# A change to a kernel

A Trainium2 kernel in raw Bass. Each change is traced through the code before it is run; then its result is given, and at the end why.

## The kernel

This version passes the check below. Parts that the changes do not touch are left out, as marked.

~~~python
from contextlib import ExitStack
import numpy as np
import concourse.bass as bass
from concourse import mybir
F32 = mybir.dt.float32
I32 = mybir.dt.int32
U32 = mybir.dt.uint32
BF16 = mybir.dt.bfloat16
F32R = mybir.dt.float32r
ALU = mybir.AluOpType
ACT = mybir.ActivationFunctionType
AX = mybir.AxisListType.X
P = 128
NB = 16
NT = 32
PHASES = (0, 7)
NEG = -1e30
TW = 11036
# ... lines 19 to 23 left out
L0F = [("gk", 16), ("gb", 16), ("w1", 1024), ("w3", 1024), ("w2", 2048), ("sw1", 128),
# ... lines 25 to 27 left out
SM = [("wlat", 96), ("wq96", 512), ("wk96", 512), ("wv96", 128), ("wproj", 512), ("bproj", 1),
# ... lines 29 to 37 left out
def width(spec):
    return sum(w for _, w in spec)
class Chain:
    def __init__(self, sem):
        self.sem, self.n = sem, 0
    def then(self, inst):
        inst.then_inc(self.sem, 1)
        self.n += 1
        return self.n
# ... lines 47 to 51 left out
        self.sem, self.base = sem, base
    def __call__(self, v):
        return self.sem, self.base + v
def past(e, sig, v):
    if v > 0:
        e.wait_ge(sig.sem, sig.base + v)
def done(inst, sig, when=True):
    if when:
        inst.then_inc(sig.sem, 1)
class Region:
    def __init__(self, ap, width_):
        self.ap, self.w, self.at = ap, width_, 0
    def get(self, n):
        a = self.at
        self.at += n
        assert self.at <= self.w, (self.at, self.w)
        return self.ap[:, a:a + n]
    def many(self, n, w):
        return [self.get(w) for _ in range(n)]
def views(tile, spec, at=0):
# ... lines 72 to 78 left out
def sems(k, kind, **totals):
    out = {}
    for n, total in totals.items():
        key = f"{kind}_{n}"
        if key not in k.counted:
            k.counted[key] = [k.ctx.enter_context(k.nc.semaphore(key)), 0]
        sem, base = k.counted[key]
        out[n] = Sig(sem, base)
        k.counted[key][1] = base + total
    return out
def setup(nc, ctx, dram, out):
# ... lines 90 to 92 left out
    sem = lambda n: ctx.enter_context(nc.semaphore(n))
    one = lambda n: Sig(sem(n), 0)
    k.cd, k.cp, k.ca, k.cq = (Chain(sem(f"s_{n}")) for n in ("dve", "pe", "act", "pool"))
# ... lines 96 to 100 left out
    k.X = sb("X", 4096)
    k.HT = sb("HT", 4096)
    k.W1 = sb("W1", width(L1F))
    k.W2 = sb("W2", width(L2F))
    k.W3 = sb("W3", width(SM))
    k.C_tile = sb("C", width(CONST))
    k.C = views(k.C_tile, CONST)
    k.modT = sb("modT", 4 * 96)
    k.gbbc = sb("gbbc", 2048)
    k.MV = sb("MV", 64)
    k.rs = sb("rs", 64)
    k.T = sb("T", TW)
    k.QK = ctx.enter_context(nc.sbuf_tensor("QK", [P, 5120], F32R))
    k.st6 = sb("st6", 24)
    k.s_aggr, k.s_h, k.s_turned, k.s_xn = one("s_aggr"), one("s_h"), one("s_turned"), one("s_xn")
# ... lines 116 to 119 left out
    k.bank = [ctx.enter_context(nc.psum_tensor(f"ps{i}", [P, 512], F32)) for i in range(8)]
# ... lines 121 to 124 left out
def transpose(k, e, out, in_):
    return e.transpose(out, in_, k.C["ident"])
def stats(k, e, i):
    n = k.n_stats
    k.n_stats += 1
    st = k.st6[:, 6 * (n % 4):6 * (n % 4) + 6]
    past(e, k.s_aggr, n - 3)
    k.cd.then(e.bn_stats(st, k.X[:, i * 128:(i + 1) * 128]))
    k.cd.hold(e)
    e.bn_aggr(k.MV[:, 2 * i:2 * i + 2], st).then_inc(k.s_aggr.sem, 1)
# ... lines 135 to 138 left out
    r.at = width(MODS)
# ... lines 140 to 175 left out
    c.then(e.scalar_tensor_tensor(out=b, in0=g, scalar=-1.0, in1=g, op0=ALU.mult, op1=ALU.max))
# ... lines 177 to 185 left out
    region.at = n
    g.col = k.modT[:, 96 * l + 80:96 * l + 96]
    return g
def gate_rows_dve(k, g, e, *ends):
# ... lines 190 to 192 left out
    for h in range(4):
        past(e, k.s_row, 4 * g.no + h - 1)
        e.tensor_tensor(g.scr[h % 2].rearrange("p (b d) -> p b d", b=4),
                        k.C["ident"].unsqueeze(1).broadcast_to([P, 4, 128]),
                        g.col[:, 4 * h:4 * h + 4].unsqueeze(2).broadcast_to([P, 4, 128]),
                        ALU.mult).then_inc(k.s_diag.sem, 1)
def gate_rows_pe(k, g, e):
    for h in range(4):
        e.wait_ge(*k.s_diag(4 * g.no + h + 1))
        past(e, k.s_rows, 4 * g.no + h - 1)
        e.matmul(k.bank[7 - h % 2][:, :], k.C["ones"], g.scr[h % 2], start=True, stop=True).then_inc(k.s_row.sem, 1)
def gate_rows_act(k, g, e):
    for h in range(4):
        e.wait_ge(*k.s_row(4 * g.no + h + 1))
        e.activation(k.gbbc[:, 512 * h:512 * h + 512], k.bank[7 - h % 2][:, :], ACT.Copy).then_inc(k.s_rows.sem, 1)
def layernorm_plan(k, l, sub, no, region):
    n = K()
    n.no, n.s_c = no, 96 * l + 48 * sub
    n.var = k.MV[:, :].rearrange("p (t c) -> p t c", c=2)[:, :, 1]
    n.mean = k.MV[:, :].rearrange("p (t c) -> p t c", c=2)[:, :, 0]
    n.rstd, n.v1 = k.rs[:, 0:32], k.rs[:, 32:64]
    n0 = region.at
    n.xn = region.many(8, 128)
    region.at = n0
    return n
def layernorm_dve(k, n, e, *ends):
    e.wait_ge(*k.s_aggr(32 * (n.no + 1)))
    for s, v in ends:
        e.wait_ge(s, v)
    e.tensor_scalar(n.v1, n.var, 1e-5, None, ALU.add).then_inc(k.s_var.sem, 1)
    e.wait_ge(*k.s_std(n.no + 1))
    k.cd.then(e.reciprocal(n.rstd, n.v1))
    k.cd.hold(e)
    for i in range(NT):
        if i > 7:
            e.wait_ge(*k.s_turned(32 * n.no + i - 7))
        e.tensor_scalar(n.xn[i % 8], k.X[:, i * 128:(i + 1) * 128], n.mean[:, i:i + 1], n.rstd[:, i:i + 1],
                        ALU.subtract, ALU.mult).then_inc(k.s_xn.sem, 1)
def layernorm_pe(k, n, e):
    for i in range(NT):
        c, j = divmod(i, 4)
        e.wait_ge(*k.s_xn(32 * n.no + i + 1))
        if c > 3:
            e.wait_ge(*k.s_h(16 * n.no + 2 * (c - 3)))
        transpose(k, e, k.bank[c % 4][:, 128 * j:128 * j + 128], n.xn[i % 8]).then_inc(k.s_turned.sem, 1)
def layernorm_act(k, n, e):
    e.wait_ge(*k.s_var(n.no + 1))
    e.activation(n.v1, n.v1, ACT.Sqrt, bias=0.0, scale=1.0).then_inc(k.s_std.sem, 1)
    for b in range(NB):
        c = b // 2
        e.wait_ge(*k.s_turned(32 * n.no + 4 * c + 4))
        e.activation(k.HT[:, b * 256:(b + 1) * 256], k.bank[c % 4][:, (b % 2) * 256:(b % 2) * 256 + 256], ACT.Identity,
                     scale=k.modT[:, n.s_c + 16 + b:n.s_c + 17 + b],
                     bias=k.modT[:, n.s_c + b:n.s_c + b + 1]).then_inc(k.s_h.sem, 1)
def attention_plan(k, l, no, w, t_w):
    a = K()
# ... lines 249 to 507 stand in the diff
    e.wait_ge(*a.t_w)
# ... lines 509 to 519 stand in the diff
    a.l, a.no, a.causal, a.w, a.t_w = l, no, causal, w, t_w
    a.scale = 8 ** -0.5
    a.slots = 4 * NB
    a.w1 = 128 if causal else 256
    a.qT, a.kT = ([k.QK[:, 512 * i + 2560 * j:512 * i + 2560 * j + 512] for i in range(5)] for j in range(2))
    R, G = Region(k.T, TW), Region(k.gbbc, 2048)
    a.PT = R.many(2, 2048)
    a.oT, a.va = R.many(2, 1024), R.many(2, 1024)
    a.whole, a.mb, a.junk = R.many(2, 512), R.many(2, 256), [k.W2[:, 384 * i:384 * i + 384] for i in range(2)]
    a.mx, a.rin = R.many(2, 32), R.many(2, 16)
    a.pick, a.hb = R.get(256).bitcast(BF16), R.get(16).bitcast(BF16)
    a.wo, a.msel, a.rows = R.get(128), R.get(4), [R.many(2, 32) for _ in range(2)]
    a.bga = R.get(16)
    a.mT = [R.get(128).bitcast(BF16) for _ in range(2)]
    a.oN, a.oc, a.yT, a.lats = G.many(2, 256), G.many(2, 256), G.many(2, 256), G.many(2, 256)
    a.far, a.near, a.side = k.bank[0:4], k.bank[4:6], k.bank[6:8]
    a.uses = {}
    for step in heads_steps(a):
        if step[0] not in ("far", "near0", "near1", "mb", "warm"):
            a.uses[step] = len(a.uses)
    n = len(a.uses)
    a.s = sems(k, "h", side=n, free0=(n + 1) // 2, free1=n // 2, far=4 * a.slots, near=4 * a.slots, max=4 * a.slots,
               exp=4 * a.slots, kept=a.slots, high=0 if causal else 4 * NB, low=4 * NB, mb=NB, ready=5)
    return a
def heads_steps(a):
    misc = {0: (("q0", 8), ("k0", 8)), 1: (("out", -9), ("nat0", -5), ("nat1", -5)),
            2: (("mt", 2), ("q1", 6), ("k1", 6)), 3: (("x", -11), ("v", 1), ("back", -7), ("lat", 9))}
    yield "wo", 0
    for s in range(-9, a.slots + 8):
        if 0 <= s < a.slots:
            yield "far", s
        if s == -3:
            yield "warm", 0
        if s % 4 == 2 and 0 <= s + 2 < a.slots:
            yield "mb", (s + 2) // 4
        if 0 <= s + 6 < a.slots:
            yield "near0", s + 6
        if 0 <= s - 1 < a.slots:
            yield "pv", s - 1
        if 0 <= s + 6 < a.slots:
            yield "near1", s + 6
        for step, ahead in misc[s % 4]:
            n = (s + ahead) // 4
            if 0 <= n < NB and (step != "lat" or a.causal):
# ... lines 564 to 566 left out
def heads_part(a, n):
    return a.qT[n // 2 % 5], a.kT[n // 2 % 5]
def heads_room(a, e, step, n):
    u = a.uses[step, n]
    past(e, a.s["free1" if u % 2 else "free0"], u // 2)
    return a.side[u % 2]
def heads_filled(a, e, step, n):
    u = a.uses[step, n]
    e.wait_ge(*a.s["side"](u + 1))
# ... lines 576 to 579 left out
def heads_pe(k, a, e):
    s, w = a.s, a.w
    e.wait_ge(*a.t_w)
    for step, n in heads_steps(a):
# ... lines 584 to 588 left out
        elif step == "far":
# ... lines 590 to 594 left out
            for kt in range(2):
                q0 = 256 - a.w1 if kt else 0
# ... lines 597 to 606 left out
        elif step in ("near0", "near1"):
# ... lines 608 to 619 left out
        elif step == "pv":
            b, c = divmod(n, 4)
            o, pt, v = heads_room(a, e, step, n), a.PT[n % 2], a.va[b % 2]
# ... lines 623 to 627 left out
            for kt in range(2):
                q0 = 256 - a.w1 if kt else 0
# ... lines 630 to 634 left out
        elif step in ("lat", "q0", "q1", "k0", "k1", "v"):
# ... lines 636 to 639 left out
            else:
                e.wait_ge(*k.s_h(16 * a.no + n + 1))
            o = heads_room(a, e, step, n)
            if step == "lat":
                e.matmul(o[0:96, 0:256], w["wlat"], x, start=True, stop=True).then_inc(s["side"].sem, 1)
            elif step == "v":
                wv = w["wv96"][0:96, :] if a.causal else w["v3"]
# ... lines 647 to 661 left out
        elif step in ("nat0", "nat1"):
            qt = int(step[3])
# ... lines 664 to 668 left out
        elif step == "back":
            o = heads_room(a, e, step, n)
            for qt in range(2):
                e.wait_ge(*heads_taken(a, f"nat{qt}", n))
# ... lines 673 to 682 left out
        elif step == "out":
# ... lines 684 to 686 left out
            e.matmul(o[:, 0:256], a.wo, a.oc[n % 2], start=True, stop=True).then_inc(s["side"].sem, 1)
# ... lines 688 to 693 left out
def heads_dve(k, a, e):
    s, w, c_ = a.s, a.w, k.cd
    filled = lambda step, n: s["side"](a.uses[step, n] + 1)
    e.wait_ge(*k.s_h(16 * a.no + 16))
# ... lines 698 to 703 left out
    turned = k.C["ident"].rearrange("p (g c d) -> p c g d", g=2, c=2)
# ... lines 705 to 714 left out
    for step, n in heads_steps(a):
        if step in ("near0", "near1"):
            b, c = divmod(n, 4)
            mx = a.mx[b % 2].rearrange("p (q g c) -> p q g c", q=2, g=4)
            for p in range(2):
                g = 2 * int(step[4]) + p
                e.wait_ge(*s["near"](4 * n + g + 1))
                if a.causal:
# ... lines 723 to 725 left out
                    e.tensor_tensor_reduce(a.junk[p][:, 128:384], a.near[p][:, 128:384], k.C["mcaus"], 1.0, -3.0e38, ALU.add,
                                           ALU.max, mx[:, 1, g, c:c + 1]).then_inc(s["max"].sem, 1)
# ... lines 728 to 730 left out
        elif step in PARTS and not a.causal:
            j, m = int(step[1]), 4 * n + PARTS.index(step)
            past(e, s["low"], m - 1)
            o, free = heads_filled(a, e, step, n)
            bias = w[f"b{step[0]}3"][:, 2 * j:2 * j + 2].unsqueeze(2).broadcast_to([P, 2, 256])
            e.tensor_tensor(a.whole[m % 2].rearrange("p (c t) -> p c t", c=2), o[:, :].rearrange("p (c t) -> p c t", c=2),
                            bias, ALU.add).then_inc(free.sem, 1)
        elif step == "mb":
# ... lines 739 to 741 left out
            if n >= 2:
                e.wait_ge(*filled("mt", n - 2))
# ... lines 744 to 748 left out
        elif step == "pv":
            b, c = divmod(n, 4)
            if b >= 2:
                e.wait_ge(*filled("nat1", b - 2))
            o, free = heads_filled(a, e, step, n)
            e.tensor_copy(a.oT[b % 2][:, 256 * c:256 * c + 256], o[:, 0:256]).then_inc(free.sem, 1)
        elif step == "v":
            v4 = a.va[n % 2].rearrange("p (t h w) -> p t h w", t=2, h=16)
            if n >= 2:
                e.wait_ge(*filled("pv", 4 * n - 5))
            o, free = heads_filled(a, e, step, n)
            p4 = o[:, 0:256].rearrange("p (t h w) -> p t h w", t=2, h=16)
            for j in range(2):
                if a.causal:
                    done(e.tensor_copy(v4[:, j, :, 0:8], p4[:, j]), free, j == 1)
                else:
                    bv = w["bv3"].rearrange("p (h w) -> p h w", h=16)
                    done(e.tensor_tensor(v4[:, j, :, 0:8], p4[:, j], bv, ALU.add), free, j == 1)
        elif step in ("nat0", "nat1"):
            qt = int(step[3])
            o3 = a.oN[n % 2][:, 128 * qt:128 * qt + 128].rearrange("p (h w) -> p h w", w=8)
            if n >= 2:
                e.wait_ge(*filled("back", n - 2))
            o, free = heads_filled(a, e, step, n)
# ... lines 773 to 775 left out
            e.tensor_tensor(o3, n3[:, :, 0:8], a.rin[qt].unsqueeze(2).broadcast_to([P, 16, 8]),
                            ALU.mult).then_inc(free.sem, 1)
        elif step == "wo":
            o, free = heads_filled(a, e, step, n)
            e.tensor_copy(a.wo, o[:, 0:128]).then_inc(free.sem, 1)
        elif step == "x":
            x = k.X[:, n * 256:n * 256 + 256]
            o, free = heads_filled(a, e, step, n)
            e.tensor_tensor(x, x, o[:, 0:256], ALU.add).then_inc(free.sem, 1)
# ... lines 785 to 787 left out
def heads_act(k, a, e):
    s, w = a.s, a.w
    filled = lambda step, n: s["side"](a.uses[step, n] + 1)
    e.wait_ge(*k.s_h(16 * a.no + 16))
    e.wait_ge(*a.t_w)
    for step, n in heads_steps(a):
        if step == "far":
            if n >= 2:
                e.wait_ge(*filled("pv", n - 2))
            for g in range(4):
                e.wait_ge(*s["far"](4 * n + g + 1))
                e.activation(a.PT[n % 2][:, 512 * g:512 * g + 256 + a.w1], a.far[g][:, 0:256 + a.w1], ACT.Exp, bias=0.0,
                             scale=a.scale).then_inc(s["exp"].sem, 1)
        elif step == "lat":
            if n >= 2:
                e.wait_ge(*filled("v", n - 2))
            o, free = heads_filled(a, e, step, n)
            e.activation(a.lats[n % 2][0:96, :], o[0:96, 0:256], ACT.Copy, bias=0.0, scale=1.0).then_inc(free.sem, 1)
        elif step in PARTS:
# ... lines 807 to 809 left out
            sign, mask = k.C["split"][:, at:at + 1], k.C["split"][:, at + 1:at + 2]
            past(e, s["far"], 8 * (2 * n + j - 4))
            if a.causal:
                past(e, s["low"], m - 1)
                o, free = heads_filled(a, e, step, n)
                e.activation(a.whole[m % 2], o[:, :], ACT.Copy, bias=0.0, scale=mask)
                e.activation(dst, o[:, :], ACT.Copy, bias=0.0, scale=sign).then_inc(free.sem, 1)
            else:
                e.wait_ge(*heads_taken(a, step, n))
                e.activation(dst, a.whole[m % 2], ACT.Copy, bias=0.0, scale=sign)
                e.activation(a.whole[m % 2], a.whole[m % 2], ACT.Copy, bias=0.0, scale=mask).then_inc(s["high"].sem, 1)
        elif step == "mt":
            past(e, s["far"], 16 * (n - 1))
            o, free = heads_filled(a, e, step, n)
            e.activation(a.mT[n % 2], o[:, 0:256], ACT.Copy, bias=0.0, scale=1.0).then_inc(free.sem, 1)
        elif step == "out":
            if n >= 2:
                e.wait_ge(*filled("x", n - 2))
            if n == 0:
                e.wait_ge(*s["ready"](5))
            o, free = heads_filled(a, e, step, n)
            e.activation(a.yT[n % 2], o[:, 0:256], ACT.Identity, bias=a.bga[:, n:n + 1],
                         scale=k.modT[:, 96 * a.l + 32 + n:96 * a.l + 33 + n]).then_inc(free.sem, 1)
        elif step == "back":
            if n >= 2:
                e.wait_ge(*filled("out", n - 2))
            o, free = heads_filled(a, e, step, n)
            e.activation(a.oc[n % 2], o[:, 0:256], ACT.Copy, bias=0.0, scale=1.0).then_inc(free.sem, 1)
def heads_pool(k, a, e):
    s = a.s
    e.wait_ge(*k.s_h(16 * a.no + 16))
    e.wait_ge(*a.t_w)
    for i in range(2):
        k.cq.then(e.memset(a.va[i], 0.0))
        k.cq.hold(e)
        e.memset(a.va[i].rearrange("p (h w) -> p h w", w=32)[:, :, 8:9], 1.0).then_inc(s["ready"].sem, 1)
        e.memset(a.mb[i], 0.0).then_inc(s["ready"].sem, 1)
    for step, n in heads_steps(a):
        if step in PARTS:
# ... lines 849 to 883 left out
    r.at = n0
def gate_groups_act(k, f, e):
    e.wait_ge(*f.s["logits"](1))
    e.activation(f.g[0], k.bank[4][:, 0:512], ACT.Exp, bias=0.0, scale=-1.0).then_inc(f.s["gexp"].sem, 1)
def gate_groups_dve(k, f, q):
    c, l, w = k.cd, f.l, f.w
    s, m, g, gr, rk, wt, den, C = f.g
# ... lines 891 to 940 left out
    q.tensor_tensor(f.comb[:, :, 0:16], w3_, bc(den, 16), ALU.mult).then_inc(f.s["comb"].sem, 1)
def moe_plan(k, l, no, gate, t_w, r):
# ... lines 943 to 947 left out
    f.sg, f.h, f.acc, f.ym = r.many(3, 512), r.many(3, 512), r.many(2, 512), r.many(2, 512)
# ... lines 949 to 958 left out
    f.s = sems(k, "f", **totals)
# ... lines 960 to 963 left out
    for sem, v in f.ends:
# ... lines 965 to 1010 left out
def moe_act(k, f, e):
    s, w, l, E = f.s, f.w, f.l, f.E
    gate_groups_act(k, f, e)
    for sem, v in f.ends:
        e.wait_ge(sem, v)
    e.wait_ge(*s["comb"](1))
    for u in range(8 * E):
# ... lines 1018 to 1020 left out
        e.activation(f.sg[u % 3], k.bank[2 * (u % 2)][:, :], ACT.Silu,
                     bias=(w["b1"][:, x_e:x_e + 1] if l == 2 else 0.0), scale=1.0).then_inc(s["silu"].sem, 1)
def moe_dve(k, f, e):
    s, w, l, E, c_ = f.s, f.w, f.l, f.E, k.cd
    for sem, v in f.ends:
# ... lines 1026 to 1032 left out
    at = [None] * 4
    for u in range(8 * E + 1):
# ... lines 1035 to 1045 left out
        if u >= 1:
            d = u - 1
            B, x_e = divmod(d, E)
            A = f.acc[B % 2]
# ... lines 1050 to 1057 left out
            for q in range(2 if two else 1):
                for j in range(4):
# ... lines 1060 to 1065 left out
                    if two:
                        src = ys[j // 2][:, 256 * (j % 2) + 128 * q:256 * (j % 2) + 128 * q + 128]
# ... lines 1068 to 1114 left out
    f.sg, f.kk, f.t, f.cd, f.pr, f.thr, f.mx, f.need, f.c8, f.top = r.many(10, 8)
    f.two, f.run, f.dst, f.pre = r.many(4, 512)
# ... lines 1117 to 1123 left out
    f.sums, f.idx, f.wt = r.get(160), r.get(32), r.get(32)
    f.sil = r.many(3, 512)
    free = Region(k.W1[:, width(L3F):width(L1F)], width(L1F) - width(L3F))
# ... lines 1127 to 1156 left out
    for sem, v in f.ends:
# ... lines 1158 to 1181 left out
        one = f.is_lo[i % 8].rearrange("p (n e) -> p n e", e=8)
# ... lines 1183 to 1214 left out
    for sem, v in f.ends:
# ... lines 1216 to 1219 left out
                     scale=1.0).then_inc(s["taken"].sem, 1)
# ... lines 1221 to 1229 left out
    e.activation(f.E0, f.E0, ACT.Exp, bias=0.0, scale=1.0).then_inc(s["gexp"].sem, 1)
# ... lines 1231 to 1235 left out
        e.activation(f.xT[x % 2], k.bank[6 + x % 2][:, :], ACT.Copy, bias=0.0, scale=1.0).then_inc(s["taken"].sem, 1)
# ... lines 1237 to 1242 left out
    c_, s, banks = k.cd, f.s, (k.bank[5], k.bank[6])
    S, Y, A, E0 = f.S, f.Y, f.A, f.E0
    sg, kk, t, cd, pr, thr, mx, need, c8 = f.sg, f.kk, f.t, f.cd, f.pr, f.thr, f.mx, f.need, f.c8
    e_t = lambda ap: ap.rearrange("p (t e) -> p e t", e=8)
    over = lambda ap: ap.unsqueeze(1).broadcast_to([P, NT, 8])
    for sem, v in f.ends:
# ... lines 1249 to 1292 left out
    half = lambda ap: ap.rearrange("p (x c) -> p x c", x=2)
# ... lines 1294 to 1296 left out
    z, src, dst = 1, f.run, f.dst
# ... lines 1298 to 1302 left out
        src, dst = dst, src
# ... lines 1304 to 1308 left out
    first, among = f.pre[:, 0:256], f.pre[:, 256:512]
# ... lines 1310 to 1319 left out
    c_.then(q.scalar_tensor_tensor(out=Y, in0=Y, scalar=1.0, in1=B, op0=ALU.add, op1=ALU.mult))
# ... lines 1321 to 1331 left out
    at = lambda ap: ap.rearrange("p (t h e) -> p t h e", h=4, e=8)
# ... lines 1333 to 1348 left out
                        ALU.is_equal).then_inc(s["one"].sem, 1)
# ... lines 1350 to 1387 left out
    src = f.E0
# ... lines 1389 to 1431 left out
    f.bias, f.eighths = k.QK[0:16, 0:2048], k.QK[0:16, 2048:2176]
    r.at = n1
# ... lines 1434 to 1437 left out
    r.at = n1
    f.ET = [r.get(8192), f.w["ew"]]
    rw.at = 0
# ... lines 1441 to 1451 left out
    for sem, v in f.t_w:
        e.wait_ge(sem, v)
def soft_pe(k, f, e):
    s, w, bank = f.s1, f.w, k.bank
# ... lines 1456 to 1499 left out
    turn = bank[7]
# ... lines 1501 to 1542 left out
    s, w, bank, c_ = f.s1, f.w, k.bank, k.cd
    turn = bank[7]
# ... lines 1545 to 1564 left out
            e.reciprocal(f.small[4 + d % 2], f.small[2 + d % 2]).then_inc(s["inv"].sem, 1)
# ... lines 1566 to 1584 left out
    e.tensor_scalar(f.sd, mv2[:, :, 1], 1e-5, None, ALU.add).then_inc(s["stats"].sem, 1)
# ... lines 1586 to 1607 left out
            e.tensor_tensor(f.dl[n % 2], bank[n % 3][:, :], f.mb[B % 2], ALU.subtract).then_inc(s["shift"].sem, 1)
# ... lines 1609 to 1612 left out
            e.reciprocal(f.rc[b % 2][:, h], bank[3 + b % 2][:, h]).then_inc(s["inv"].sem, 1)
# ... lines 1614 to 1628 left out
    s, w, bank = f.s1, f.w, k.bank
# ... lines 1630 to 1641 left out
                e.activation(f.L[i % 2][:, 512 * j:512 * j + 512], bank[j][:, :], ACT.Copy).then_inc(s["taken"].sem, 1)
        if i >= 1:
            e.wait_ge(*s["shift"](i))
            e.activation(f.E[(i - 1) % 4], f.E[(i - 1) % 4], ACT.Exp).then_inc(s["exps"].sem, 1)
# ... lines 1646 to 1689 left out
                            bc(f.small[i % 2], 32), ALU.subtract).then_inc(s["shift"].sem, 1)
# ... lines 1691 to 1735 left out
    for sem, v in f.t_w:
        e.wait_ge(sem, v)
def filled(f, B, i):
    return f.s["proj"], 13 * B + i + 1
def taken(f, B, i):
    if i < MIX:
        return f.s["ra"], 7 * B + i + 1
    if i < TDA:
        return f.s["rd"], 6 * B + i - MIX + 1
    if i < GP:
        return f.s["ra"], 7 * B + i - TDA + 3
    return f.s["rd"], 6 * B + 6
# ... lines 1748 to 1759 left out
        for _ in f:
            pass
        for _ in p:
# ... lines 1763 to 1767 left out
        bk = k.bank[4 + u % 3]
# ... lines 1769 to 1861 left out
    bank = lambda i: k.bank[4 + (13 * B + i) % 3]
# ... lines 1863 to 1881 left out
    e.activation(d, d, ACT.Exp, scale=-1.0).then_inc(s["decay"].sem, 1)
# ... lines 1883 to 1928 left out
    w, s, c_ = f.w, f.s, k.cd
    x, dx = k.HT[:, 512 * B:512 * B + 512], f.dxa[B % 2]
    bank = lambda i: k.bank[4 + (13 * B + i) % 3]
# ... lines 1932 to 1953 left out
    s, c_ = f.s, k.cd
# ... lines 1955 to 1971 left out
        R, Kx = f.Rr[i % 2], f.Kr[i % 2]
# ... lines 1973 to 2013 left out
    s, w, c_ = f.s2, f.w, k.cd
# ... lines 2015 to 2056 left out
    e.memset(f.Pq, 1.0).then_inc(f.s["one"].sem, 1)
    e.memset(f.Qq, 1.0).then_inc(f.s["one"].sem, 1)
# ... lines 2059 to 2063 left out
        e.memset(t, 0.0).then_inc(f.s["zero"].sem, 1)
# ... lines 2065 to 2070 left out
        sm = views(k.W3, SM)
# ... lines 2072 to 2228 left out
    at = 0
# ... lines 2230 to 2250 left out
def _layouts(i):
    A = {n: np.asarray(v) for n, v in i.items()}
# ... lines 2253 to 2260 left out
    wk = A["L0_attn_Wk"].reshape(8, 64, 128)
    bk = A["L0_attn_bk"].reshape(8, 64)
# ... lines 2263 to 2285 left out
    col = lambda n: A[n].reshape(-1)
# ... lines 2287 to 2324 left out
~~~

## The check

Each version is built for the chip and then run in the instruction-level simulator with its race detector on. The run must end, and the outputs must be finite and agree with the reference within bounds. A version can fail by a data race, a semaphore race, a deadlock, NaN or inf, wrong values, a read of memory that it has not written, or a refusal by the build. The simulator fills memory that was never written with NaN and refuses most reads of bytes that still belong to an earlier tile. The race detector takes semaphore waits and drains, with what follows from them, as order. Queue order serves between TensorE's matmuls and transposes, except in the row-tile case below; on another engine it does not order a compute instruction's write after an earlier compute instruction's read, whatever the distance. It also counts as data races, when nothing orders them, two engines on one PSUM bank and 32-partition quadrant, reads included; two matmuls from different row tiles of one tiling mode into one bank and quadrant; and two Pool instructions in which different Q7 cores both read or both write the same 16 partitions, the cores being counted from each operand's start partition. A wait on an engine's compute instruction covers its earlier compute instructions. Most reads of SBUF or PSUM bytes last written under another tensor's name are refused, padding included.

## Change 1, to the kernel above

~~~diff
--- before.py
+++ after.py
@@ -249,259 +249,260 @@
     a.l, a.w, a.t_w, a.no = l, w, t_w, no
     a.nG, a.HG, a.d, a.CH = 8, 8, 64, 4
     a.scale = a.d ** -0.5
-    a.per = 2 * a.HG // 4
-    a.groups, a.units = NB * a.nG, NB * a.nG * a.per
-    R, G = Region(k.T, TW), Region(k.gbbc, 2048)
+    a.groups, a.units = NB * a.nG, 2 * NB * a.nG
+    R, G, W = Region(k.T, TW), Region(k.gbbc, 2048), Region(k.W3, width(SM))
     a.qT, a.kT = R.many(2, 1024), R.many(2, 256)
     a.nv = 3
     a.va = G.many(a.nv, 128)
-    a.Pr = R.many(3, 1024) + [G.get(1024)]
-    a.Sm = R.many(3, 1024)
-    a.PT = [k.W3[:, 1024 * i:1024 * i + 1024] for i in range(2)]
-    a.mxs, a.ngs, a.ess, a.dens, a.rins, a.tks = (R.many(4, 4) for _ in range(6))
+    a.Sm = R.many(2, 1536)
+    a.Pr = R.many(2, 1536) + [W.get(1536), k.W2[:, width(L0F):width(L0F) + 1536]]
+    a.PT = W.many(2, 1536)
+    a.mxs, a.ngs, a.ess, a.dens, a.rins, a.tks = (R.many(4, 8) for _ in range(6))
     a.oT = R.many(2, a.CH * 256)
     a.yT = G.get(256)
     a.nsink = R.get(64)
     b_ = k.bank
     a.Sb, a.Tb, a.Ob, a.side, a.acc = b_[0:3], b_[3:5], b_[5], b_[6], b_[7]
-    a.uses = {}
-    for step in attention_steps(a):
-        if step[0] in ("q0", "q1", "kv"):
-            a.uses[step] = len(a.uses)
-    u, tiles = a.units, attention_turns(a, a.units)
-    a.s = sems(k, "a", zero=a.nv, half=2 * u, masked=2 * u, shift=u, sshift=u, exps=u, sexp=u, inv=u, norm=u, turn=tiles,
-               even=(tiles + 1) // 2, odd=tiles // 2, values=u, o=u, side=len(a.uses), free=len(a.uses), out=a.groups,
-               y=NB, yread=NB, x=NB)
+    a.uses = {("q0", 0): 0, ("kv", 0): 1, ("q1", 0): 2}
+    for n in range(1, a.groups):
+        for part in ("q0", "kv", "q1"):
+            a.uses[part, n] = len(a.uses)
+    u = a.units
+    a.s = sems(k, "a", zero=a.nv, early=u, half=3 * u, masked=3 * u, shift=u, sshift=u, exps=u, sexp=u, inv=u, norm=2 * u, turn=3 * u,
+               even=2 * u, odd=u, values=u, o=u, side=len(a.uses), free=len(a.uses), out=a.groups, y=NB, yread=NB, x=NB)
     return a
-def attention_steps(a):
-    per, late = a.per, 5
-    before, after = {}, {}
-    for n in range(a.groups):
-        for p, part in enumerate(("q0", "q1", "kv")):
-            before.setdefault(max(0, n * per - 4 + p), []).append((part, n))
-        at = n * per + per - 1 + late
-        after.setdefault(at, []).append(("out", n))
-        if n % a.nG == a.nG - 1:
-            after.setdefault(at + 1, []).append(("x", n))
-    for i in range(a.units + late + 5):
-        first = [("scores", i)] if i < a.units else []
-        if 1 <= i < a.units + 1:
-            first.append(("weigh", i - 1))
-        if 3 <= i < a.units + 3:
-            first.append(("turn", i - 3))
-        yield from before.get(i, []) + first if i == 0 else first + before.get(i, [])
-        if i < a.units:
-            yield ("exps", i)
-        if 4 <= i < a.units + 4:
-            yield ("values", i - 4)
-        yield from after.get(i, [])
-def attention_place(a, i):
-    n, r = divmod(i, a.per)
-    qt, s4 = divmod(r, a.HG // 4)
-    return n, qt, s4, 1 + qt
-def attention_turns(a, i):
-    if i <= 0:
-        return 0
-    n, r = divmod(i, a.per)
-    return n * (a.per + a.per // 2) + r + max(0, r - a.per // 2)
+TURN_LAG = 3
+def attention_rounds(a):
+    for i in range(a.units + 6):
+        at = lambda lag: i - lag if 0 <= i - lag < a.units else None
+        n, odd = divmod(i, 2)
+        ahead = n + 1 if n + 1 < a.groups else None
+        done_ = n - 3 if 0 <= n - 3 < a.groups else None
+        yield i, at, odd, ahead, done_
 def attention_pe(k, a, e):
-    s, w, per = a.s, a.w, a.per
+    s, w = a.s, a.w
     h0 = 16 * a.no
-    turns = lambda i: attention_turns(a, i)
     taken = lambda step, n: a.uses[step, n] + 1
     e.wait_ge(*k.s_h(h0 + 16))
     e.wait_ge(*a.t_w)
-    for step, n in attention_steps(a):
-        if step in ("q0", "q1", "kv"):
-            b, g = divmod(n, a.nG)
-            x = k.HT[:, b * 256:(b + 1) * 256]
-            past(e, s["free"], a.uses[step, n])
-            e.wait_ge(*k.s_h(h0 + b + 1))
-            if step == "kv":
-                e.matmul(a.side[:, 0:256], w["wk"][:, 128 * g:128 * g + 128], x, start=True, stop=True)
-                for j in range(2):
-                    done(e.matmul(a.side[:, 256 + 64 * j:320 + 64 * j], x[:, 128 * j:128 * j + 128],
-                                  w["wv"][:, 64 * g:64 * g + 64], start=True, stop=True), s["side"], j == 1)
+    def project(step, n):
+        b, g = divmod(n, a.nG)
+        x = k.HT[:, b * 256:(b + 1) * 256]
+        past(e, s["free"], a.uses[step, n])
+        if step == "kv":
+            e.matmul(a.side[:, 0:256], w["wk"][:, 128 * g:128 * g + 128], x, start=True, stop=True)
+            for j in range(2):
+                done(e.matmul(a.side[:, 256 + 64 * j:320 + 64 * j], x[:, 128 * j:128 * j + 128],
+                              w["wv"][:, 64 * g:64 * g + 64], start=True, stop=True), s["side"], j == 1)
+        else:
+            j = int(step[1])
+            for c in range(2):
+                done(e.matmul(a.side[:, 256 * c:256 * c + 256],
+                              w["wq"][:, 512 * g + 128 * (2 * j + c):512 * g + 128 * (2 * j + c) + 128], x,
+                              start=True, stop=True), s["side"], c == 1)
+    def scores(i):
+        n, s4 = divmod(i, 2)
+        q, kt = a.qT[n % 2], a.kT[n % 2]
+        e.wait_ge(*s["free"](max(taken(f"q{s4}", n), taken("kv", n))))
+        past(e, s["masked"], 3 * i)
+        for p, qt, j, last in ((0, 0, 0, 0), (1, 1, 0, 0), (0, 0, 1, 0), (0, 1, 0, 0), (1, 1, 1, 1), (0, 1, 1, 1),
+                               (1, 0, 0, 0), (1, 0, 1, 1)):
+            r, c, w_ = slice(64 * p, 64 * p + 64), 2 * s4 + j, 256 if qt else 128
+            o = a.Sb[p][:, 256 * j:256 * j + 256] if qt else a.Sb[2][:, 256 * p + 128 * j:256 * p + 128 * j + 128]
+            if (p, qt, j) == (1, 0, 0):
+                e.wait_ge(*s["early"](i + 1))
+            m = e.matmul(o, q[r, 256 * c + 128 * qt:256 * c + 128 * qt + 128], kt[r, 0:w_], start=True, stop=True)
+            done(m, s["half"], last)
+            done(m, s["early"], (p, qt, j) == (0, 0, 1))
+    def turn(i):
+        pr = a.Pr[i % 4]
+        for c in range(3):
+            t = 3 * i + c
+            if c == 0:
+                e.wait_ge(*s["norm"](2 * i + 1))
+                past(e, s["odd"], i)
+            elif c == 1:
+                past(e, s["even"], 2 * i)
             else:
-                j = int(step[1])
-                for c in range(2):
-                    done(e.matmul(a.side[:, 256 * c:256 * c + 256],
-                                  w["wq"][:, 512 * g + 128 * (2 * j + c):512 * g + 128 * (2 * j + c) + 128], x,
-                                  start=True, stop=True), s["side"], c == 1)
-        elif step == "scores":
-            i = n
-            n, qt, s4, nk = attention_place(a, i)
-            q, kt, w_ = a.qT[n % 2], a.kT[n % 2], 128 * nk
-            e.wait_ge(*s["free"](max(taken(f"q{s4}", n), taken("kv", n))))
-            for j in range(2):
-                for p in range(2):
-                    half = 2 * i + p
-                    c, r = 2 * s4 + j, slice(64 * p, 64 * p + 64)
-                    if j == 0:
-                        past(e, s["masked"], half - 2)
-                    done(e.matmul(a.Sb[half % 3][:, w_ * j:w_ * j + w_], q[r, 256 * c + 128 * qt:256 * c + 128 * qt + 128],
-                                  kt[r, 0:w_], start=True, stop=True), s["half"], j == 1)
-        elif step == "turn":
-            i = n
-            n, qt, s4, nk = attention_place(a, i)
-            for c in range(nk):
-                t = turns(i) + c
-                bk = a.Tb[t % 2]
-                e.wait_ge(*s["norm"](i + 1))
-                past(e, s["odd"] if t % 2 else s["even"], t // 2)
-                for h in range(4):
-                    done(transpose(k, e, bk[:, 128 * h:128 * h + 128],
-                                   a.Pr[i % 4][:, 256 * h + 128 * c:256 * h + 128 * c + 128]), s["turn"], h == 3)
-        elif step == "values":
-            i = n
-            n, qt, s4, nk = attention_place(a, i)
-            v, pt = a.va[n % a.nv], a.PT[i % 2]
-            e.wait_ge(*s["free"](taken("kv", n)))
-            past(e, s["o"], i)
-            for c in range(nk):
-                t = turns(i) + c
-                e.wait_ge(*s["odd" if t % 2 else "even"](t // 2 + 1))
-                x = pt[:, 512 * c:512 * c + 512].rearrange("p (a r q) -> p r a q", a=2, r=2)
-                for r in range(2):
-                    done(e.matmul(a.Ob[64 * r:64 * r + 64, 0:256], v[:, 64 * c:64 * c + 64], x[:, r],
-                                  start=(c == 0), stop=(c == nk - 1)), s["values"], c == nk - 1 and r == 1)
-        elif step == "out":
+                e.wait_ge(*s["norm"](2 * i + 2))
+                past(e, s["even"], 2 * i + 1)
+            for h in range(4):
+                x = pr[:, 256 * h + 128 * c:256 * h + 128 * c + 128] if c < 2 else pr[:, 1024 + 128 * h:1152 + 128 * h]
+                done(transpose(k, e, a.Tb[t % 2][:, 128 * h:128 * h + 128], x), s["turn"], h == 3)
+    def values(i):
+        v, pt = a.va[i // 2 % a.nv], a.PT[i % 2]
+        past(e, s["o"], i)
+        for c in range(3):
+            e.wait_ge(*(s["odd"](i + 1) if c == 1 else s["even"](2 * i + (2 if c else 1))))
+            x = pt[:, 512 * c:512 * c + 512].rearrange("p (a r q) -> p r a q", a=2, r=2)
+            at, tile = (256, c) if c < 2 else (0, 0)
+            for r in range(2):
+                done(e.matmul(a.Ob[64 * r:64 * r + 64, at:at + 256], v[:, 64 * tile:64 * tile + 64], x[:, r],
+                              start=(c != 1), stop=(c != 0)), s["values"], c == 2 and r == 1)
+    for step in ("q0", "kv", "q1"):
+        project(step, 0)
+    for i, at, odd, ahead, n in attention_rounds(a):
+        if at(0) is not None:
+            scores(i)
+        if odd and ahead is not None:
+            project("kv", ahead)
+        if not odd and n is not None:
             b, g = divmod(n, a.nG)
             past(e, s["x"], b)
-            e.wait_ge(*s["o"]((n + 1) * per))
+            e.wait_ge(*s["o"](2 * n + 2))
             for c in range(a.CH):
                 done(e.matmul(a.acc[:, 0:256], w["wo"][:, (g * a.CH + c) * 128:(g * a.CH + c + 1) * 128],
                               a.oT[n % 2][:, 256 * c:256 * c + 256], start=(g == 0 and c == 0),
                               stop=(g == a.nG - 1 and c == a.CH - 1)), s["out"], c == a.CH - 1)
-        elif step == "x":
+        if at(TURN_LAG) is not None:
+            turn(at(TURN_LAG))
+        if ahead is not None:
+            project("q1" if odd else "q0", ahead)
+        if odd and n is not None and n % a.nG == a.nG - 1:
             e.wait_ge(*s["y"](n // a.nG + 1))
             for j in range(2):
                 done(transpose(k, e, a.acc[:, 128 * j:128 * j + 128], a.yT[:, 128 * j:128 * j + 128]), s["yread"], j == 1)
+        if at(TURN_LAG) is not None:
+            values(at(TURN_LAG))
 def attention_dve(k, a, e):
-    s, w, per, c_ = a.s, a.w, a.per, k.cd
-    turns = lambda i: attention_turns(a, i)
-    filled = lambda step, n: a.uses[step, n] + 1
+    s, w, c_ = a.s, a.w, k.cd
     e.wait_ge(*k.s_h(16 * a.no + 16))
     e.wait_ge(*a.t_w)
     c_.then(e.tensor_scalar(a.nsink, w["sink"], -1.0, None, ALU.mult))
     c_.hold(e)
     e.wait_ge(*s["zero"](a.nv))
-    for step, n in attention_steps(a):
-        if step == "scores":
-            i = n
-            n, qt, s4, nk = attention_place(a, i)
-            w_, g = 128 * nk, n % a.nG
-            mx, ng, tk = a.mxs[i % 4], a.ngs[i % 4], a.tks[i % 4]
+    def project(step, n):
+        g = n % a.nG
+        e.wait_ge(*s["side"](a.uses[step, n] + 1))
+        past(e, s["half"], 6 * (n - 1))
+        if step == "q1":
+            for c in range(2):
+                done(e.tensor_scalar(a.qT[n % 2][:, 512 + 256 * c:768 + 256 * c], a.side[:, 256 * c:256 * c + 256],
+                                     w["bq"][:, 4 * g + 2 + c:4 * g + 3 + c], None, ALU.add), s["free"], c == 1)
+        else:
+            e.tensor_scalar(a.kT[n % 2], a.side[:, 0:256], w["bk"][:, g:g + 1], None, ALU.add)
+            past(e, s["values"], 2 * (n + 1 - a.nv))
+            bv = w["bv"][:, 64 * g:64 * g + 64].unsqueeze(1).broadcast_to([P, 2, 64])
+            e.tensor_tensor(a.va[n % a.nv].rearrange("p (t w) -> p t w", t=2),
+                            a.side[:, 256:384].rearrange("p (t w) -> p t w", t=2), bv, ALU.add).then_inc(s["free"].sem, 1)
+    def mask(i, bank):
+        sm, mx = a.Sm[i % 2], a.mxs[i % 4]
+        e.wait_ge(*s["half"](3 * i + (1 if bank == 1 else 3)))
+        for x in range(4 if bank == 2 else 2):
+            h = x if bank == 2 else 2 * bank + x
+            if bank == 2:
+                o, src, m, col = sm[:, 1024 + 128 * h:1152 + 128 * h], a.Sb[2][:, 128 * x:128 * x + 128], \
+                    k.C["mwin"][:, 128:256], h
+            else:
+                o, src, m, col = sm[:, 256 * h:256 * h + 256], a.Sb[bank][:, 256 * x:256 * x + 256], k.C["mwin"], 4 + h
+            done(e.tensor_tensor_reduce(o, src, m, 1.0, -3.0e38, ALU.add, ALU.max, mx[:, col:col + 1]), s["masked"],
+                 x == (3 if bank == 2 else 1))
+    both = lambda ap: ap.rearrange("p (t h) -> p t h", t=2)
+    for step in ("kv", "q1"):
+        project(step, 0)
+    for i, at, odd, ahead, n in attention_rounds(a):
+        v = at(TURN_LAG + 1)
+        if v is not None:
+            m, s4 = divmod(v, 2)
+            e.wait_ge(*s["values"](v + 1))
+            past(e, s["out"], m - 1)
+            e.tensor_copy(a.oT[m % 2].rearrange("p (s a t q) -> p s t a q", s=2, a=2, t=2)[:, s4],
+                          a.Ob[:, :].rearrange("p (t a q) -> p t a q", t=2, a=2)).then_inc(s["o"].sem, 1)
+        if at(0) is not None:
+            past(e, s["exps"], i - 1)
             past(e, s["shift"], i - 3)
-            mask = k.C["mwin"] if nk == 2 else k.C["mwin"][:, 128:256]
-            sm = a.Sm[i % 3]
-            past(e, s["exps"], i - 2)
-            for p in range(2):
-                bk = a.Sb[(2 * i + p) % 3]
-                e.wait_ge(*s["half"](2 * i + p + 1))
-                for j in range(2):
-                    h = 2 * p + j
-                    done(e.tensor_tensor_reduce(sm[:, 256 * h:256 * h + w_], bk[:, j * w_:j * w_ + w_], mask, 1.0,
-                                                -3.0e38, ALU.add, ALU.max, mx[:, h:h + 1]), s["masked"], j == 1)
-            e.wait_ge(*s["masked"](2 * i + 2))
+            mask(i, 1)
+        if odd and ahead is not None:
+            project("kv", ahead)
+        t = at(TURN_LAG)
+        if t is not None:
+            e.wait_ge(*s["turn"](3 * t + 2))
+            past(e, s["values"], t - 1)
+            e.tensor_copy(a.PT[t % 2][:, 512:1024], a.Tb[(3 * t + 1) % 2][:, :]).then_inc(s["odd"].sem, 1)
+        if at(0) is not None:
+            mask(i, 0)
+            mask(i, 2)
+            ng, tk = a.ngs[i % 4], a.tks[i % 4]
+            q0 = 8 * (i // 2 % a.nG) + 4 * (i % 2)
+            over = lambda ap: ap[:, q0:q0 + 4].unsqueeze(1).broadcast_to([P, 2, 4])
+            e.wait_ge(*s["masked"](3 * i + 3))
             past(e, s["exps"], i - 3)
-            q0 = 8 * g + 4 * s4
-            e.scalar_tensor_tensor(out=ng, in0=mx, scalar=-a.scale, in1=a.nsink[:, q0:q0 + 4], op0=ALU.mult,
+            e.scalar_tensor_tensor(out=both(ng), in0=both(a.mxs[i % 4]), scalar=-a.scale, in1=over(a.nsink), op0=ALU.mult,
                                    op1=ALU.min).then_inc(s["shift"].sem, 1)
             e.wait_ge(*s["shift"](i + 1))
             past(e, s["sexp"], i - 3)
-            e.tensor_tensor(tk, ng, w["sink"][:, q0:q0 + 4], ALU.add).then_inc(s["sshift"].sem, 1)
-        elif step == "weigh":
-            i = n
-            den, rin = a.dens[i % 4], a.rins[i % 4]
-            e.wait_ge(*s["exps"](i + 1))
-            e.wait_ge(*s["sexp"](i + 1))
-            c_.then(e.tensor_tensor(den, den, a.ess[i % 4], ALU.add))
+            e.tensor_tensor(both(tk), both(ng), over(w["sink"]), ALU.add).then_inc(s["sshift"].sem, 1)
+        d = at(1)
+        if d is not None:
+            den, rin = a.dens[d % 4], a.rins[d % 4]
+            e.wait_ge(*s["exps"](d + 1))
+            e.wait_ge(*s["sexp"](d + 1))
+            c_.then(e.tensor_tensor(den, den, a.ess[d % 4], ALU.add))
             c_.hold(e)
-            past(e, s["norm"], i - 3)
+            past(e, s["norm"], 2 * (d - 3))
             e.reciprocal(rin, den).then_inc(s["inv"].sem, 1)
-        elif step == "turn":
-            i = n
-            n, qt, s4, nk = attention_place(a, i)
-            for c in range(nk):
-                t = turns(i) + c
-                if t % 2:
-                    e.wait_ge(*s["turn"](t + 1))
-                    past(e, s["values"], i - 1)
-                    e.tensor_copy(a.PT[i % 2][:, 512 * c:512 * c + 512], a.Tb[1][:, :]).then_inc(s["odd"].sem, 1)
-        elif step == "values":
-            i = n
-            n, qt, s4, nk = attention_place(a, i)
-            o3 = a.oT[n % 2].rearrange("p (c q) -> p c q", c=4)[:, :, 128 * qt:128 * qt + 128]
-            e.wait_ge(*s["values"](i + 1))
-            past(e, s["out"], n - 1)
-            e.tensor_copy(o3[:, 2 * s4:2 * s4 + 2, :],
-                          a.Ob[:, 0:256].rearrange("p (a q) -> p a q", a=2)).then_inc(s["o"].sem, 1)
-        elif step == "q1":
-            g = n % a.nG
-            e.wait_ge(*s["side"](filled(step, n)))
-            past(e, s["half"], 2 * per * (n - 1))
-            for c in range(2):
-                done(e.tensor_scalar(a.qT[n % 2][:, 512 + 256 * c:768 + 256 * c], a.side[:, 256 * c:256 * c + 256],
-                                     w["bq"][:, 4 * g + 2 + c:4 * g + 3 + c], None, ALU.add), s["free"], c == 1)
-        elif step == "kv":
-            g = n % a.nG
-            e.wait_ge(*s["side"](filled(step, n)))
-            past(e, s["half"], 2 * per * (n - 1))
-            e.tensor_scalar(a.kT[n % 2], a.side[:, 0:256], w["bk"][:, g:g + 1], None, ALU.add)
-            past(e, s["values"], per * (n + 1 - a.nv))
-            bv = w["bv"][:, 64 * g:64 * g + 64].unsqueeze(1).broadcast_to([P, 2, 64])
-            e.tensor_tensor(a.va[n % a.nv].rearrange("p (t w) -> p t w", t=2),
-                            a.side[:, 256:384].rearrange("p (t w) -> p t w", t=2), bv, ALU.add).then_inc(s["free"].sem, 1)
-        elif step == "out":
-            b, g = divmod(n, a.nG)
-            if g == a.nG - 1:
+        if odd and ahead is not None:
+            project("q1", ahead)
+        if n is not None and n % a.nG == a.nG - 1:
+            b = n // a.nG
+            if not odd:
                 ga = k.modT[:, 96 * a.l + 32 + b:96 * a.l + 33 + b]
                 e.wait_ge(*s["out"](n + 1))
                 past(e, s["yread"], b)
                 e.tensor_scalar(a.yT, a.acc[:, 0:256], w["bo"], ga, ALU.add, ALU.mult).then_inc(s["y"].sem, 1)
-        elif step == "x":
-            b = n // a.nG
-            x = k.X[:, b * 256:b * 256 + 256]
-            e.wait_ge(*s["yread"](b + 1))
-            e.tensor_tensor(x, x, a.acc[:, 0:256], ALU.add).then_inc(s["x"].sem, 1)
-            e.wait_ge(*s["x"](b + 1))
-            stats(k, e, 2 * b)
-            stats(k, e, 2 * b + 1)
+            else:
+                x = k.X[:, b * 256:b * 256 + 256]
+                e.wait_ge(*s["yread"](b + 1))
+                e.tensor_tensor(x, x, a.acc[:, 0:256], ALU.add).then_inc(s["x"].sem, 1)
+                e.wait_ge(*s["x"](b + 1))
+                stats(k, e, 2 * b)
+                stats(k, e, 2 * b + 1)
 def attention_act(k, a, e):
-    s, w, per = a.s, a.w, a.per
-    turns = lambda i: attention_turns(a, i)
+    s, w = a.s, a.w
     e.wait_ge(*k.s_h(16 * a.no + 16))
     e.wait_ge(*a.t_w)
-    for step, n in attention_steps(a):
-        if step == "exps":
-            i = n
-            w_, pr = 128 * attention_place(a, i)[3], a.Pr[i % 4]
-            e.wait_ge(*s["shift"](i + 1))
-            past(e, s["turn"], turns(i - 3))
-            past(e, s["inv"], i - 3)
-            for h in range(4):
-                done(e.activation(pr[:, 256 * h:256 * h + w_], a.Sm[i % 3][:, 256 * h:256 * h + w_], ACT.Exp,
-                                  bias=a.ngs[i % 4][:, h:h + 1], scale=a.scale,
-                                  accum_out=a.dens[i % 4][:, h:h + 1]), s["exps"], h == 3)
-            e.wait_ge(*s["sshift"](i + 1))
-            e.activation(a.ess[i % 4], a.tks[i % 4], ACT.Exp, bias=0.0, scale=1.0).then_inc(s["sexp"].sem, 1)
-        elif step == "turn":
-            i = n
-            for c in range(attention_place(a, i)[3]):
-                t = turns(i) + c
-                if t % 2 == 0:
-                    e.wait_ge(*s["turn"](t + 1))
-                    past(e, s["values"], i - 1)
-                    e.activation(a.PT[i % 2][:, 512 * c:512 * c + 512], a.Tb[0][:, :], ACT.Copy, bias=0.0,
-                                 scale=1.0).then_inc(s["even"].sem, 1)
-        elif step == "q0":
-            g = n % a.nG
-            e.wait_ge(*s["side"](a.uses[step, n] + 1))
-            past(e, s["half"], 2 * per * (n - 1))
-            for c in range(2):
-                done(e.activation(a.qT[n % 2][:, 256 * c:256 * c + 256], a.side[:, 256 * c:256 * c + 256], ACT.Identity,
-                                  bias=w["bq"][:, 4 * g + c:4 * g + c + 1], scale=1.0), s["free"], c == 1)
+    def project(n):
+        g = n % a.nG
+        e.wait_ge(*s["side"](a.uses["q0", n] + 1))
+        past(e, s["half"], 6 * (n - 1))
+        for c in range(2):
+            done(e.activation(a.qT[n % 2][:, 256 * c:256 * c + 256], a.side[:, 256 * c:256 * c + 256], ACT.Identity,
+                              bias=w["bq"][:, 4 * g + c:4 * g + c + 1], scale=1.0), s["free"], c == 1)
+    def weights(i, first, last):
+        for x in range(first, last):
+            c = 4 + x if x < 4 else x - 4
+            at, w_ = (256 * x, 256) if x < 4 else (1024 + 128 * (x - 4), 128)
+            done(e.activation(a.Pr[i % 4][:, at:at + w_], a.Sm[i % 2][:, at:at + w_], ACT.Exp,
+                              bias=a.ngs[i % 4][:, c:c + 1], scale=a.scale,
+                              accum_out=a.dens[i % 4][:, c:c + 1]), s["exps"], x == 7)
+    def turned(i, c):
+        e.wait_ge(*s["turn"](3 * i + c + 1))
+        if c == 0:
+            past(e, s["values"], i - 1)
+        e.activation(a.PT[i % 2][:, 512 * c:512 * c + 512], a.Tb[(3 * i + c) % 2][:, :], ACT.Copy, bias=0.0,
+                     scale=1.0).then_inc(s["even"].sem, 1)
+    project(0)
+    for i, at, odd, ahead, n in attention_rounds(a):
+        x, t = at(1), at(TURN_LAG)
+        if x is not None:
+            e.wait_ge(*s["shift"](x + 1))
+            past(e, s["turn"], 3 * (x - 3))
+            past(e, s["inv"], x - 3)
+            weights(x, 0, 2)
+        if t is not None:
+            turned(t, 0)
+        if x is not None:
+            weights(x, 2, 3)
+        if t is not None:
+            turned(t, 2)
+        if x is not None:
+            weights(x, 3, 5)
+        if not odd and ahead is not None:
+            project(ahead)
+        if x is not None:
+            weights(x, 5, 8)
+            e.wait_ge(*s["sshift"](x + 1))
+            e.activation(a.ess[x % 4], a.tks[x % 4], ACT.Exp, bias=0.0, scale=1.0).then_inc(s["sexp"].sem, 1)
 def attention_pool(k, a, e):
     s = a.s
     e.wait_ge(*k.s_h(16 * a.no + 16))
@@ -509,11 +510,11 @@
     for v in a.va:
         e.memset(v, 0.0).then_inc(s["zero"].sem, 1)
     for i in range(a.units):
-        w_ = 128 * attention_place(a, i)[3]
-        pr = a.Pr[i % 4].rearrange("p (h t) -> p h t", h=4)[:, :, 0:w_]
         e.wait_ge(*s["inv"](i + 1))
-        e.tensor_tensor(pr, pr, a.rins[i % 4].unsqueeze(2).broadcast_to([P, 4, w_]),
-                        ALU.mult).then_inc(s["norm"].sem, 1)
+        for at, w_, c in ((0, 256, 4), (1024, 128, 0)):
+            pr = a.Pr[i % 4][:, at:at + 4 * w_].rearrange("p (h t) -> p h t", h=4)
+            e.tensor_tensor(pr, pr, a.rins[i % 4][:, c:c + 4].unsqueeze(2).broadcast_to([P, 4, w_]),
+                            ALU.mult).then_inc(s["norm"].sem, 1)
 PARTS = ("q0", "k0", "q1", "k1")
 def heads_plan(k, l, no, causal, w, t_w):
     a = K()
~~~

### Trace

1. The diff in order.
- Plan: 256 units (NB 16 × 8 groups × 2), each holding both query tiles. `Sm` is 2×1536. `Pr` is two slots in T, one in W3 and one in W2's tail. `PT` is 2×1536 in W3. Statistics widen to 8 columns. `uses` and the totals change, and `early` is new.
- `attention_steps`, `attention_place` and `attention_turns` give way to `attention_rounds`.
- PE: `project`, `scores` on banks 0-2, `turn` on 3-4, `values` on 5, then out and x on 7.
- DVE: `project`, `mask`, the oT copy, the odd turn copy, shift, reciprocal, y and x.
- ACT: q0, weights in pieces, two turn copies.
- Pool: two multiplies per unit.

2. Space in T, in words: qT 2048, kT 512, Sm 3072, Pr 3072, statistics 6×4×8=192, oT 2048, nsink 64. The sum is 11008 against `TW = 11036`, 112 bytes per partition spare. gbbc takes 384+256 of 2048. W3 takes 4608 words, asserted against `width(SM)`, and W2 takes 1536 after L0F. The rest of those specs, and the DMAs into W2 and W3, are left out, so neither width nor reload order can be formed from print.

3. Do two row tiles meet in one bank? p=0 reads partitions 0-63 and p=1 reads 64-127. Bank 0 gets only p=0 and bank 1 only p=1. Bank 2 gets both. There, (0,0,0) and (0,0,1) come first, the latter incrementing `early`, and (1,0,0) waits `early(i+1)`. The next unit's p=0 write follows `past(masked, 3*i)`, met only after DVE waited `half(3i)`, the last p=1 matmul. Both directions are ordered by semaphores.

4. Is bank 1 complete at `half(3i+1)`? The increments are on (1,1,1), (0,1,1) and (1,0,1). Bank 1's matmuls are (1,1,0) and (1,1,1), both done by the first. The Trainium skill (TensorE page) says matmuls complete in program order. Remaining writes touch banks 0 and 2 while DVE reads 1. `mask(i,0)` and `mask(i,2)` wait `half(3i+3)`. `masked` gains three per unit.

5. Column mapping. Wide head h=2p+j lies in bank p at 256j, Sm at 256h, maximum column 4+h. Narrow head h lies in bank 2 at 128h, Sm at 1024+128h, column h. `weights` uses c=4+x for x<4, else x-4. Pool uses rins from 4 for the wide block and 0 for the narrow. All agree, and `over` repeats the four sinks for both halves, highest slice 60:64.

6. Turn banks, t=3i+c. Unit 0 uses banks 0,1,0 and unit 1 uses 1,0,1. For c=0 the previous user t-2 is unit i-1 c=1, drained by DVE: `odd` ≥ i. For c=1 it is unit i-1 c=2: `even` ≥ 2i. For c=2 it is this unit's c=0: `even` ≥ 2i+1. Unit 255 ends at turn 768, even 512, odd 256, matching totals 3u, 2u, u. Norm waits 2i+1 and 2i+2 match Pool's wide, then narrow order.

7. `values`: c=0 and c=1 accumulate at columns 256:512 with start then stop; c=2 goes to 0:256 with start. Does that start spoil the first group? The PSUM page of the Trainium skill says it clears bits, not data, and that group has finished. The copy reads t=0 from 0:256 (query tile 0) and t=1 from 256:512; the oT index 512s+256a+128t+q matches what out reads. Bank 5 is rewritten only after `past(o, i)`.

8. Slot reuse.
- Sm[i%2] waits exps i-1, meaning unit i-2 is read.
- Pr[x%4] waits turn 3(x-3), unit x-4 fully transposed, hence also multiplied.
- dens and ess wait inv x-3. rins wait norm 2(d-3).
- PT waits values t-1 on both writers.
- kT and qT wait half 6(n-1), the last of group n-2. va waits values 2(n-2), the last of group n-3.
- oT waits out m-1.

9. Is DVE's own read of `ng` for `tk` ordered before its rewrite four units later? exps i-3 alone does not cover it. However, round i-1 waited `sexp(i-1)`, and ACT issues each sexp after `sshift`, so that older read is finished. mx is covered by `past(shift, i-3)`.

10. `free` has two incrementers, ACT for q0 and DVE for kv and q1. Can a value be met by the wrong one? PE numbers uses 3n, 3n+1, 3n+2 in issue order and starts each only after `free` reaches that number, and each consumer waits its own `side` count. Values 1,2,3 and then 4,5,6 are strictly in turn. Scores of an even unit wait 3n+2 and of an odd one 3n+3. The removed kv wait in `values` is covered by that scores wait on PE, and the removed per-block s_h wait by `s_h(h0 + 16)`.

11. Deadlock, middle round r=20. PE scores(20) needs masked 60, from DVE round 19. turn(17) needs norm 35, whose reciprocal DVE issued in round 18; c=2 needs ACT's `turned(17,0)`, preceded only by shift(20) from DVE round 19. q0 for group 11 needs free 33, from DVE round 19. values(17) needs odd 18, copied by DVE before mask 0. DVE's reciprocal for unit 19 needs ACT weights of this round, which need only turn, q0 and sshift(20). Round 21: PE kv and DVE kv both precede the turn, and PE's q1 waits for that kv. No cycle. Startup passes as q0, kv, q1 on side 1, 2, 3.

12. Tail: out of group n is in round 2n+6 and waits `o(2n+2)`, copied in DVE round 2n+5. Group 127 lands in round 260, y there, x in 261, the last of 262 rounds. acc is reused after `past(x, b)`. In-place X plus stats waits x(b+1).

13. Operands: Pool touches SBUF only, the PSUM writers are TensorE, and each matmul output stays within one bank. Every Pr and PT column is written before being read, including the W2 slot, under that tensor's own name.

14. Weighing. No printed line gives a fault. The riskiest new access is the two-row-tile use of bank 2, closed by `e.wait_ge(*s["early"](i + 1))` and `past(e, s["masked"], 3 * i)`. What remains is the size and reload order of W3 and W2's tail, in unprinted lines. The forecast is a pass.

Verdict before the run: it passes the check (chance of passing: 79 in 100).

### Result

The version passed the check. It also gave the right result on a Trainium2 chip.

## Why change 1 passed

A near version failed with a data race:

~~~text
PsumBankConflict: PSUM bank conflict (core 0): PE WRITE(ps2) and the earlier PE WRITE(ps2) both use PSUM bank 2, partitions 0-31, and nothing orders them: the earlier instruction is PE instruction #66 and engine PE is only synchronized with PE instructions through #61. PSUM collision: two Tensor Engine matmuls from different row tiles (stationary operands at SBUF partitions 0 and 64, tiling mode 64x128) write the same PSUM bank quadrant (partitions 0-127 and 0-127) without ordering. The PE array runs different row tiles of one tiling mode concurrently; on trn2 this is NRT error 1004 (PSUM_COLLISION) at 4 or more fp32 columns per matmul and silently wrong sums at 1-2 columns.
[cut]
~~~

From that version to this one:

~~~diff
--- before.py
+++ after.py
@@ -269,5 +269,5 @@
             a.uses[part, n] = len(a.uses)
     u = a.units
-    a.s = sems(k, "a", zero=a.nv, half=3 * u, masked=3 * u, shift=u, sshift=u, exps=u, sexp=u, inv=u, norm=2 * u, turn=3 * u,
+    a.s = sems(k, "a", zero=a.nv, early=u, half=3 * u, masked=3 * u, shift=u, sshift=u, exps=u, sexp=u, inv=u, norm=2 * u, turn=3 * u,
                even=2 * u, odd=u, values=u, o=u, side=len(a.uses), free=len(a.uses), out=a.groups, y=NB, yread=NB, x=NB)
     return a
@@ -310,6 +310,9 @@
             r, c, w_ = slice(64 * p, 64 * p + 64), 2 * s4 + j, 256 if qt else 128
             o = a.Sb[p][:, 256 * j:256 * j + 256] if qt else a.Sb[2][:, 256 * p + 128 * j:256 * p + 128 * j + 128]
-            done(e.matmul(o, q[r, 256 * c + 128 * qt:256 * c + 128 * qt + 128], kt[r, 0:w_], start=True, stop=True),
-                 s["half"], last)
+            if (p, qt, j) == (1, 0, 0):
+                e.wait_ge(*s["early"](i + 1))
+            m = e.matmul(o, q[r, 256 * c + 128 * qt:256 * c + 128 * qt + 128], kt[r, 0:w_], start=True, stop=True)
+            done(m, s["half"], last)
+            done(m, s["early"], (p, qt, j) == (0, 0, 1))
     def turn(i):
         pr = a.Pr[i % 4]
~~~

The easiest place to break is bank 2 inside `scores`. Four narrow matmuls write `a.Sb[2]`: those with p=0 take operands at partition 0, those with p=1 at partition 64, so they are different row tiles sharing one bank. Within a unit the order is (0,0,0), (0,0,1), then (1,0,0), (1,0,1). `e.wait_ge(*s["early"](i + 1))` stands before (1,0,0). `early` rises once per unit, on (0,0,1), so it covers both p=0 writes.

The near version has neither that wait nor that increment. Its message names two PE writes to `ps2` from operands at partitions 0 and 64, the earlier being PE instruction #66, while PE is synchronized with PE only through #61. The pair is a p=0 and a p=1 narrow matmul of one unit, since the only order the passing version adds is between those two; the message does not give the loop index.

The deciding rule is in the message and in the Trainium skill's PSUM page: different row tiles may not write one bank and quadrant concurrently, so queue order is not enough and software must synchronize. Across units, `past(e, s["masked"], 3 * i)` suffices, since DVE reached that count only after waiting for `half` 3i, raised by the previous unit's (1,0,1). Banks 0 and 1 each receive a single row tile.

The trace in hindsight. The forecast was right. Step 3 decided it: it found the two row tiles in bank 2, and named both the `early` wait and the `masked` wait for the return direction. Step 11 is false in "preceded only by shift(20)": before `turned(17,0)`, ACT also waits for `turn` 48 and `inv` 16 for unit 19. Its "need only turn, q0 and sshift(20)" is false too: the ACT weights of that round also stand behind `shift` 20, `inv` 16 and, inside `turned(17,0)`, `values` 16. All of these come from earlier rounds, so the finding of no cycle stands. Steps 2 and 14 left the widths and reload order of W3 and W2's tail open, in left-out lines; the passing build and run settle them for this kernel.

To carry over. When matmuls of one tiling mode whose operands start at partition 0 and at partition 64 are regrouped into one PSUM bank and quadrant, look for a semaphore wait or an explicit drain between the two row tiles in both directions, within one unit and from one unit to the next; issue order on TensorE does not serve.
